# A change to a kernel

A Trainium2 kernel in raw Bass. Each change is traced through the code before it is run; then its result is given, and at the end why.

## The inputs

The reference program's inputs, by name, type and shape:

~~~text
x: float32 [64, 128, 128]
adj: float32 [64, 128, 128]
L0_gnn_epsilon: float32 []
L0_gnn_W1: float32 [128, 512]
L0_gnn_b1: float32 [512]
L0_gnn_rms_weight: float32 [512]
L0_gnn_W2: float32 [512, 128]
L0_gnn_b2: float32 [128]
L1_gnn_w_se: float32 [3, 128]
L1_gnn_b_se: float32 [3]
L1_gnn_conv1_w: float32 [128, 128, 1]
L1_gnn_bn1_g: float32 [128]
L1_gnn_bn1_b: float32 [128]
L1_gnn_bn1_m: float32 [128]
L1_gnn_bn1_v: float32 [128]
L1_gnn_conv2_w: float32 [128, 128, 17]
L1_gnn_bn2_g: float32 [128]
L1_gnn_bn2_b: float32 [128]
L1_gnn_bn2_m: float32 [128]
L1_gnn_bn2_v: float32 [128]
L1_gnn_w_msg: float32 [128, 128]
L1_gnn_b_msg: float32 [128]
L1_gnn_w_ih: float32 [384, 256]
L1_gnn_b_ih: float32 [384]
L1_gnn_w_hh: float32 [384, 128]
L1_gnn_b_hh: float32 [384]
~~~

## The kernel

This version passes the check below. Parts that the changes do not touch are left out, as marked.

~~~python
from contextlib import ExitStack
import numpy as np
import concourse.bass as bass
from concourse import mybir
from concourse.alu_op_type import AluOpType as ALU
F32 = mybir.dt.float32
F32R = mybir.dt.float32r
ACT = mybir.ActivationFunctionType
P = 128
GRAPHS = 64
PER = 4
T = PER * P
NG = GRAPHS // PER
HC = 4
TAPS = 17
HALF = TAPS // 2
PH = P // 2
PADDED = PH + 4
P1_COLS = PH + 2
LN_EPS, RMS_EPS, BN_EPS = 1e-5, 1e-6, 1e-5
SEEDS = 3
LOOP_FIRST, LOOP_END = 2, 12
W_COLS = {"w1": HC * P, "conv1": P, "msg": P, "se": P, "hh": 3 * P, "w2": HC * P, "ih": 6 * P, "conv2": TAPS * P,
          "conv2_pairs": (TAPS - 1) * P // 2}
W_AT = {}
for _name in W_COLS:
    W_AT[_name] = sum(W_COLS[n] for n in W_AT)
W_TOTAL = sum(W_COLS.values())
V_NAMES = (["b1_0", "b1_1", "b1_2", "b1_3", "rms_0", "rms_1", "rms_2", "rms_3", "b2", "bse",
            "bn1_g", "bn2_g", "bn1_b", "bn2_b", "bn1_m", "bn2_m", "bn1_v", "bn2_v",
            "bih_r", "bih_z", "bih_n", "bhh_r", "bhh_z", "bhh_n"])
V_AT = {n: i for i, n in enumerate(V_NAMES)}
def build(nc, x_nodes, x_feats, adj_t, weights, vectors, b_msg, epsilon, out):
    with ExitStack() as ctx:
        def sb(name, shape, dt=F32):
            return ctx.enter_context(nc.sbuf_tensor(name, shape, dt))
        def sem(name):
            return ctx.enter_context(nc.semaphore(name))
        w_hi = sb("w_hi", [P, W_TOTAL], F32R)
        w_lo = sb("w_lo", [P, W_TOTAL], F32R)
        late_tiles = sb("late_tiles", [P, 15, T])
        assert W_TOTAL <= 15 * T
        w_raw = late_tiles[:].rearrange("p i t -> p (i t)")[:, 0:W_TOTAL]
# ... lines 44 to 46 left out
        vec = sb("vec", [P, len(V_NAMES)])
        b_msg_sb = sb("b_msg_sb", [P, PER, P])
        eps_col = sb("eps_col", [P, 1])
        eye = sb("eye", [P, P])
        eps_eye = sb("eps_eye", [P, PER, P])
        ones = sb("ones", [P, P], F32R)
        mean_col = sb("mean_col", [P, 1])
        minus_half = sb("minus_half", [P, PER])
        hb_bias = sb("hb_bias", [P, HC])
        bn_scale = sb("bn_scale", [P, 2])
        bn2_minus = sb("bn2_minus", [P, 1])
        bn_root = sb("bn_root", [P, 2])
        bn_inv = sb("bn_inv", [P, 2])
        bn_ms = sb("bn_ms", [P, 2])
        bn_bias = sb("bn_bias", [P, 2])
        gate_sum = sb("gate_sum", [P, 2])
        gate_bias = sb("gate_bias", [P, 2])
        x_in = sb("x_in", [P, 2, PER, P])
        adj_in = sb("adj_in", [P, 2, PER, P])
# ... lines 66 to 87 left out
        silu_hi = sb("silu_hi", [P, HC, T], F32R)
# ... lines 89 to 112 left out
        bank = [ctx.enter_context(nc.psum_tensor(f"bank{i}", [P, T], F32)) for i in range(8)]
        conv2_p0, conv2_p2 = bank[0][:, 0:PER * PH], bank[0][:, PER * PH:T]
        conv2_p1 = bank[2][:, 0:PER * P1_COLS]
# ... lines 116 to 118 left out
        rms_ps = r_ps = bank[4]
        z_ps, hn_ps, in_ps = bank[5], bank[6], bank[7]
        w1_ps = [bank[3], bank[5], bank[6], bank[7]]
        raw_loaded = [sem(f"raw_loaded{i}") for i in range(3)]
        small_loaded = sem("small_loaded")
        split_hi, split_lo_first, split_lo_rest = sem("split_hi"), sem("split_lo_first"), sem("split_lo_rest")
        const_ready, eye_zeroed, eye_ready = sem("const_ready"), sem("eye_zeroed"), sem("eye_ready")
        prep, root_ready = sem("prep"), sem("root_ready")
        x_loaded = [sem(f"x_loaded{i}") for i in range(2)]
        adj_loaded = [sem(f"adj_loaded{i}") for i in range(2)]
        xT_loaded = [sem(f"xT_loaded{i}") for i in range(2)]
# ... lines 130 to 146 left out
        w2_done, x1_ready, x1_nodes_done = sem("w2_done"), sem("x1_ready"), sem("x1_nodes_done")
        stats2_ready, moments2_ready, var2_ready = sem("stats2_ready"), sem("moments2_ready"), sem("var2_ready")
        rstd2_ready, shift2_ready, h2_nodes_ready = sem("rstd2_ready"), sem("shift2_ready"), sem("h2_nodes_ready")
        pairs_ready = sem("pairs_ready")
        h2_done, h2_ready, h2_hi_ready, h2_lo_ready = sem("h2_done"), sem("h2_ready"), sem("h2_hi_ready"), sem("h2_lo_ready")
        conv1_done, c1_ready, c1_hi_ready, c1_lo_ready = sem("conv1_done"), sem("c1_ready"), sem("c1_hi_ready"), sem("c1_lo_ready")
        seed_done, dist_ops_ready, dist_done, a_ready = sem("seed_done"), sem("dist_ops_ready"), sem("dist_done"), sem("a_ready")
# ... lines 154 to 157 left out
        p1_done, p1_ready, mix_ready, even_part_ready = sem("p1_done"), sem("p1_ready"), sem("mix_ready"), sem("even_part_ready")
# ... lines 159 to 165 left out
        def need(eng, semaphore, groups):
            if type(groups) is int:
                if groups <= 0:
                    return
                groups = min(groups, NG)
            eng.wait_ge(semaphore, groups)
        def need_load(eng, semaphores, g, parity):
            eng.wait_ge(semaphores[parity], g * 8 + (16 - 8 * parity))
        def steps(eng, step, first=-3, last=NG):
            for t in range(first, LOOP_FIRST):
                step(t, t % 2)
            with eng.Fori(LOOP_FIRST, LOOP_END, 2) as t:
                for k in range(2):
                    step(t + k if k else t, (LOOP_FIRST + k) % 2)
            for t in range(LOOP_END, last + 1):
                step(t, t % 2)
        def has(t, lag):
            return type(t) is not int or 0 <= t + lag < NG
        def w(part, name, block):
            at = W_AT[name] + block * P
            return part[:, at:at + P]
        def bias(name):
            return vec[:, V_AT[name]:V_AT[name] + 1]
        def cols(name, n):
            return vec[:, V_AT[name]:V_AT[name] + n]
        def graph(j):
            return slice(j * P, (j + 1) * P)
        LOTS = [slice(0, W_AT["ih"]), slice(W_AT["ih"], W_AT["conv2"]), slice(W_AT["conv2"], W_TOTAL)]
        block = ctx.enter_context(nc.Block())
        @block.sync
        def _(sp):
            def load_x(g, parity):
                need(sp, h1_ready, g - 1)
                sp.dma_start(x_in[:, parity], x_nodes[g]).then_inc(x_loaded[parity], 16)
                need(sp, adj_eps_ready, g - 1)
                sp.dma_start(adj_in[:, parity], adj_t[g]).then_inc(adj_loaded[parity], 16)
            def load_xT(g, parity):
                need(sp, x1_ready, g - 1)
                sp.dma_start(xT_in[:, parity], x_feats[g]).then_inc(xT_loaded[parity], 16)
            def load_mask(g, parity):
                need(sp, a_ready, g - 1)
                sp.dma_start(mask_in[:, parity], adj_t[g]).then_inc(mask_loaded[parity], 16)
            def store(g):
                need(sp, out_ready, g + 1)
                sp.dma_start(out[g], out_sb).then_inc(stored, 16)
            def load_weights(lot):
                at = slice(LOTS[lot].start, min(LOTS[lot].stop, weights.shape[1]))
                sp.dma_start(w_raw[:, at], weights[:, at]).then_inc(raw_loaded[lot], 16)
            sp.dma_start(vec[:], vectors).then_inc(small_loaded, 16)
            sp.dma_start(eps_col[:], epsilon.partition_broadcast(P)).then_inc(small_loaded, 16)
            sp.dma_start(b_msg_sb[:], b_msg.partition_broadcast(P)).then_inc(small_loaded, 16)
            load_x(0, 0)
            load_weights(0)
            load_weights(2)
            load_weights(1)
            load_x(1, 1)
            load_xT(0, 0)
            load_xT(1, 1)
            def step(t, parity):
                if has(t, 4) and not (type(t) is int and t + 4 < 2):
                    load_x(t + 4, parity)
                if has(t, 2) and not (type(t) is int and t + 2 < 2):
                    load_xT(t + 2, parity)
                if has(t, 1):
                    load_mask(t + 1, 1 - parity)
                if has(t, -1):
                    store(t - 1)
            for t in range(-2, 1):
                step(t, t % 2)
            with sp.Fori(1, 11, 2) as t:
                for k in range(2):
                    step(t + k if k else t, (1 + k) % 2)
            for t in range(11, NG + 1):
                step(t, t % 2)
            sp.wait_ge(stored, 16 * NG)
        @block.tensor
        def _(pe):
# ... lines 243 to 245 left out
            def with_high(out_ps, name, block_, hi, first):
                nc.tensor.matmul(out_ps, w(w_hi, name, block_), hi, start=first, stop=False)
                nc.tensor.matmul(out_ps, w(w_lo, name, block_), hi, start=False, stop=False)
            def with_low(out_ps, name, block_, lo, last):
                return nc.tensor.matmul(out_ps, w(w_hi, name, block_), lo, start=False, stop=last)
            def conv1(g):
                need(pe, h2_hi_ready, g + 1)
                with_high(conv1_ps[:], "conv1", 0, h2_hi[:], True)
                need(pe, h2_lo_ready, g + 1)
                with_low(conv1_ps[:], "conv1", 0, h2_lo[:], True).then_inc(conv1_done, 1)
            def seeds(g):
                need(pe, ms_eps_ready, g + 2)
                exact(seed_ps[:], "se", 0, h2_hi[:], h2_lo[:], True, True).then_inc(seed_done, 1)
            def messages(g):
                for j in range(PER):
                    ps = msg_ps[:, graph(j)]
                    nc.tensor.matmul(ps, h2_hi[:, graph(j)], w(w_hi, "msg", 0), start=True, stop=False)
                    nc.tensor.matmul(ps, h2_hi[:, graph(j)], w(w_lo, "msg", 0), start=False, stop=False)
                    last = nc.tensor.matmul(ps, h2_lo[:, graph(j)], w(w_hi, "msg", 0), start=False, stop=True)
                last.then_inc(msg_done, 1)
            def aggregate(g):
                need(pe, h1_ready, g + 1)
                need(pe, adj_eps_ready, g + 1)
                need(pe, c1_ready, g - 1)
                for j in range(PER):
                    last = nc.tensor.matmul(agg_ps[:, graph(j)], h1[:, j], adj_eps[:, j], start=True, stop=True)
                last.then_inc(agg_done, 1)
            def rms_rows(g):
                need(pe, diag_ready, g + 1)
                need(pe, tanh_r_ready, g - 1)
                nc.tensor.matmul(rms_ps[:], ones[:], diag_hi[:].rearrange("p g n -> p (g n)"), start=True, stop=False)
                nc.tensor.matmul(rms_ps[:], ones[:], diag_lo[:].rearrange("p g n -> p (g n)"), start=False,
                                 stop=True).then_inc(rms_done, 1)
            def w1(g):
                need(pe, agg_hi_ready, g + 1)
                need(pe, agg_lo_ready, g + 1)
                for c, (semaphore, groups) in enumerate(((msg_sum_ready, g - 1), (tanh_z_ready, g - 2),
                                                         (gh_n_ready, g - 2), (n_in_ready, g - 2))):
                    need(pe, semaphore, groups)
                    exact(w1_ps[c][:], "w1", c, agg_hi[:], agg_lo[:], True, True).then_inc(w1_done[c], 1)
# ... lines 286 to 293 left out
            def half_conv(out_ps, width, phase, tap_blocks, parts):
                n_taps = len(tap_blocks)
                order = sorted(range(n_taps), key=lambda k: abs(k - HALF // 2))
                for k in order[parts]:
                    s = k - HALF // 2
                    a = max(0, -s) & ~1
                    b = width if k == order[0] else min(width, (PH - s + 1) & ~1)
                    hi, lo = (c[:, phase, :, a + s + 1:b + s + 1] for c in (c1_hi, c1_lo))
                    last = exact(out_ps[:, :, a:b], *tap_blocks[k], hi, lo, k == order[0], k == order[-1])
                return last
            even_taps = [("conv2", 2 * a) for a in range(HALF + 1)]
            odd_taps = [("conv2", 2 * a + 1) for a in range(HALF)]
            pair_taps = [("conv2_pairs", a) for a in range(HALF)] + [("conv2", TAPS - 1)]
            def conv2_p1_product(g):
                need(pe, c1_hi_ready, g + 1)
                need(pe, c1_lo_ready, g + 1)
                need(pe, dist_ops_ready, g + 1)
                half_conv(conv2_p1.rearrange("p (g n) -> p g n", g=PER), P1_COLS, 0, odd_taps,
                          slice(None)).then_inc(p1_done, 1)
            def conv2_p0_product(g):
                need(pe, conv_sum_ready, g)
                half_conv(conv2_p0.rearrange("p (g n) -> p g n", g=PER), PH, 1, even_taps, slice(None))
            def conv2_p2_product(g, parts):
                need(pe, c1_sum_hi_ready, g + 1)
                need(pe, c1_sum_lo_ready, g + 1)
                return half_conv(conv2_p2.rearrange("p (g n) -> p g n", g=PER), PH, 2, pair_taps, parts)
            def w2(g, c):
                if c == 0:
                    need(pe, p1_ready, g)
                need(pe, silu_hi_ready[c], g + 1)
                need(pe, silu_lo_ready[c], g + 1)
                last = exact(w2_ps[:], "w2", c, silu_hi[:, c], silu_lo[:, c], c == 0, c == HC - 1)
                if c == HC - 1:
                    last.then_inc(w2_done, 1)
# ... lines 328 to 335 left out
            def x1_by_nodes(g, parity):
                need(pe, x1_ready, g + 1)
                need(pe, exp_ready, g)
                for j in range(PER):
                    last = nc.tensor.transpose(x1_nodes_ps[:, graph(j)], x1[:, parity, graph(j)], eye[:])
                last.then_inc(x1_nodes_done, 1)
            def mean_squares(g):
                need(pe, sq_sum_ready, g + 1)
                need(pe, x1_ready, g)
                for j in range(PER):
                    last = nc.tensor.matmul(ms_ps[:, j:j + 1], sq[:, 0, graph(j)], mean_col[:], start=True, stop=True)
                last.then_inc(ms_done, 1)
            def h2_by_features(g):
                need(pe, h2_nodes_ready, g + 1)
                need(pe, nmp_hi_ready, g)
                need(pe, nmp_lo_ready, g)
                for j in range(PER):
                    last = nc.tensor.transpose(h2_ps[:, graph(j)], h2_nodes[:, j], eye[:])
                last.then_inc(h2_done, 1)
            def gates_early(g):
# ... lines 356 to 364 left out
                exact(z_ps[:], "ih", 4, nmp_hi[:], nmp_lo[:], False, False)
                exact(hn_ps[:], "hh", 2, h2_hi[:], h2_lo[:], True, True).then_inc(hn_done, 1)
                exact(in_ps[:], "ih", 5, nmp_hi[:], nmp_lo[:], True, False)
            def gates_late(g):
                need(pe, xc_hi_ready, g + 1)
                with_high(r_ps[:], "ih", 0, xc_hi[:], False)
                need(pe, xc_lo_ready, g + 1)
                with_low(r_ps[:], "ih", 0, xc_lo[:], True).then_inc(r_done, 1)
                exact(z_ps[:], "ih", 1, xc_hi[:], xc_lo[:], False, True).then_inc(z_done, 1)
                exact(in_ps[:], "ih", 2, xc_hi[:], xc_lo[:], False, True).then_inc(in_done, 1)
            def step(t, parity):
                if has(t, 0):
                    if type(t) is int and t == 0:
                        pe.wait_ge(split_hi, 3)
                        pe.wait_ge(split_lo_rest, 2)
                    conv1(t)
                    seeds(t)
                    messages(t)
                if has(t, 2):
                    if type(t) is int and t == -2:
                        pe.wait_ge(eye_ready, 1)
                        pe.wait_ge(const_ready, 1)
                    aggregate(t + 2)
                    if type(t) is int and t == -2:
                        pe.wait_ge(split_hi, 1)
                        pe.wait_ge(split_lo_first, 1)
                        pe.wait_ge(small_loaded, 48)
                if has(t, 1):
                    rms_rows(t + 1)
                if has(t, 0):
                    conv2_p1_product(t)
                    distances(t)
                if has(t, 2):
                    w1(t + 2)
                if has(t, 0):
                    conv2_p0_product(t)
                if has(t, 1):
                    w2(t + 1, 0)
                    w2(t + 1, 1)
                if has(t, 0):
                    gather(t)
                if has(t, 1):
                    w2(t + 1, 2)
                    w2(t + 1, 3)
                if has(t, 0):
                    conv2_p2_product(t, slice(0, 6))
                if has(t, 1):
                    x1_by_nodes(t + 1, 1 - parity)
                if has(t, 0):
                    conv2_p2_product(t, slice(6, None)).then_inc(conv2_done, 1)
                if has(t, 0):
                    gates_early(t)
                if has(t, 2):
                    mean_squares(t + 2)
                if has(t, 1):
                    h2_by_features(t + 1)
                if has(t, 0):
                    gates_late(t)
            steps(pe, step)
        @block.scalar
        def _(act):
            act.wait_ge(prep, 1)
            nc.scalar.activation(bn_root[:], bn_root[:], ACT.Sqrt).then_inc(root_ready, 1)
            def split_high(lot):
                act.wait_ge(raw_loaded[lot], 16)
                if lot == 2:
                    act.wait_ge(pairs_ready, 1)
                nc.scalar.copy(w_hi[:, LOTS[lot]], w_raw[:, LOTS[lot]]).then_inc(split_hi, 1)
            for lot in range(3):
                split_high(lot)
            act.wait_ge(prep, 10)
            def r_and_z(g):
                need(act, r_done, g + 1)
                need(act, r_gh_ready, g)
                nc.scalar.activation(tanh_r, r_ps[:], ACT.Tanh, bias=gate_bias[:, 0:1], scale=0.5).then_inc(tanh_r_ready, 1)
                need(act, hn_done, g + 1)
                nc.scalar.activation(gh_n, hn_ps[:], ACT.Identity, bias=bias("bhh_n")).then_inc(gh_n_ready, 1)
                need(act, z_done, g + 1)
                need(act, z_part_ready, g)
                nc.scalar.activation(tanh_z, z_ps[:], ACT.Tanh, bias=gate_bias[:, 1:2], scale=0.5).then_inc(tanh_z_ready, 1)
            def n_of(g):
                need(act, n_in_ready, g + 1)
# ... lines 447 to 472 left out
            def silu_tanh(g, chunks):
                for c in chunks:
                    need(act, v_ready[c], g + 1)
                    need(act, silu_ready[(c + 2) % HC], g + (1 if c >= 2 else 0))
                    nc.scalar.activation(tanh_v[:, c % 2], v[:, c % 2], ACT.Tanh).then_inc(tanh_ready[c], 1)
# ... lines 478 to 490 left out
            def layernorm1_relu(g, parity):
                need(act, shift1_ready, g + 1)
                need(act, agg_done, g)
                for j in range(PER):
                    last = nc.scalar.activation(h1[:, j], x_in[:, parity, j], ACT.Relu, bias=shift1[:, j:j + 1],
                                                scale=rstd1[:, j:j + 1])
                last.then_inc(h1_ready, 1)
            def gathered_high(g):
                need(act, nmp_done, g + 1)
                need(act, in_done, g)
                nc.scalar.copy(nmp_hi[:], nmp_ps[:]).then_inc(nmp_hi_ready, 1)
            def layernorm2_relu(g):
                need(act, shift2_ready, g + 1)
                need(act, h2_done, g)
                for j in range(PER):
                    last = nc.scalar.activation(h2_nodes[:, j], x1_nodes_ps[:, graph(j)], ACT.Relu,
                                                bias=shift2[:, j:j + 1], scale=rstd2[:, j:j + 1])
                last.then_inc(h2_nodes_ready, 1)
# ... lines 509 to 518 left out
            def step(t, parity):
                if has(t, -1):
                    r_and_z(t - 1)
                if has(t, 0):
                    conv1_relu(t)
                    distance_operands(t)
                if has(t, -1):
                    n_of(t - 1)
                if has(t, 2):
                    aggregate_high(t + 2)
                if has(t, 1):
                    silu_tanh(t + 1, (0, 1))
                if has(t, 0):
                    p1_scaled(t)
                if has(t, 1):
                    silu_tanh(t + 1, (2,))
                if has(t, 0):
                    exponential(t)
                if has(t, 1):
                    silu_tanh(t + 1, (3,))
                if has(t, 2):
                    hidden(t + 2, parity)
                if has(t, 0):
                    gathered_high(t)
                if has(t, 3):
                    layernorm1_relu(t + 3, 1 - parity)
                if has(t, 1):
                    layernorm2_relu(t + 1)
                if has(t, 0):
                    conv2_high(t)
                if has(t, 1):
                    h2_full(t + 1, 1 - parity)
            steps(act, step)
        @block.vector
        def _(dve):
            done = [0]
            def chained(ins):
                done[0] += 1
                ins.then_inc(prep, 1)
                dve.wait_ge(prep, done[0])
            for phase in range(3):
                for c in (c1_hi, c1_lo):
# ... lines 561 to 563 left out
            nc.vector.memset(dist_r[32:64], -0.5)
            nc.vector.memset(mean_col[:], 1.0 / (HC * P))
            nc.vector.memset(minus_half[:], -0.5)
            nc.vector.memset(ones[:].bitcast(F32), 1.0).then_inc(const_ready, 1)
            dve.wait_ge(small_loaded, 48)
            chained(nc.vector.tensor_scalar(bn_root[:], cols("bn1_v", 2), BN_EPS, None, ALU.add))
            chained(nc.vector.tensor_scalar(cols("rms_0", HC), cols("rms_0", HC), 0.5, None, ALU.mult))
            chained(nc.vector.tensor_tensor(hb_bias[:], cols("b1_0", HC), cols("rms_0", HC), ALU.mult))
            chained(nc.vector.tensor_tensor(gate_sum[:], cols("bih_r", 2), cols("bhh_r", 2), ALU.add))
            chained(nc.vector.tensor_scalar(gate_bias[:], gate_sum[:], 0.5, None, ALU.mult))
            dve.wait_ge(root_ready, 1)
            chained(nc.vector.reciprocal(bn_inv[:], bn_root[:]))
            chained(nc.vector.tensor_tensor(bn_scale[:], bn_inv[:], cols("bn1_g", 2), ALU.mult))
            chained(nc.vector.tensor_tensor(bn_ms[:], bn_scale[:], cols("bn1_m", 2), ALU.mult))
            chained(nc.vector.tensor_tensor(bn_bias[:], cols("bn1_b", 2), bn_ms[:], ALU.subtract))
            chained(nc.vector.tensor_scalar(bn2_minus[:], bn_scale[:, 1:2], -1.0, None, ALU.mult))
            def split_low_first():
                dve.wait_ge(split_hi, 1)
                nc.vector.tensor_tensor(w_lo[:, LOTS[0]], w_raw[:, LOTS[0]], w_hi[:, LOTS[0]].bitcast(F32),
                                        ALU.subtract).then_inc(split_lo_first, 1)
            def reset_and_input(g):
                need(dve, tanh_r_ready, g + 1)
                need(dve, gh_n_ready, g + 1)
                need(dve, n_in_ready, g)
                nc.vector.scalar_tensor_tensor(r_gh, tanh_r, 1.0, gh_n, ALU.add, ALU.mult).then_inc(r_gh_ready, 1)
                need(dve, r_gh_ready, g + 1)
                need(dve, in_done, g + 1)
                need(dve, n_ready, g)
                nc.vector.scalar_tensor_tensor(n_in, r_gh, 0.5, in_ps[:], ALU.mult, ALU.add).then_inc(n_in_ready, 1)
            def interior(padded, a, b):
                return padded[:, a:b].rearrange("p ph g i -> p (ph g) i")[:, :, 1:PH + 1]
# ... lines 595 to 618 left out
            def aggregate_low(g):
                need(dve, agg_hi_ready, g + 1)
                nc.vector.tensor_tensor(agg_lo[:], agg_ps[:], agg_hi[:].bitcast(F32), ALU.subtract).then_inc(agg_lo_ready, 1)
# ... lines 622 to 649 left out
            def layernorm1_stats(g, parity):
                need_load(dve, x_loaded, g, parity)
                for j in range(PER):
                    last = nc.vector.bn_stats(stats1[:, j], x_in[:, parity, j])
                last.then_inc(stats1_ready, 1)
# ... lines 655 to 663 left out
            def layernorm1_shift(g):
                need(dve, rstd1_ready, g + 1)
                need(dve, h1_ready, g)
                nc.vector.scalar_tensor_tensor(shift1[:], moments1[:, :, 0], -1.0, rstd1[:], ALU.mult, ALU.mult).then_inc(shift1_ready, 1)
            def gathered_low(g):
                need(dve, nmp_hi_ready, g + 1)
                nc.vector.tensor_tensor(nmp_lo[:], nmp_ps[:], nmp_hi[:].bitcast(F32), ALU.subtract).then_inc(nmp_lo_ready, 1)
# ... lines 671 to 680 left out
            def layernorm2_stats(g):
                need(dve, x1_nodes_done, g + 1)
                for j in range(PER):
                    last = nc.vector.bn_stats(stats2[:, j], x1_nodes_ps[:, graph(j)])
                last.then_inc(stats2_ready, 1)
# ... lines 686 to 698 left out
            def rms_diagonals(g):
                need(dve, rms_ready, g + 1)
                need(dve, diag_ready, g)
                nc.vector.tensor_copy(rms_hi[:], rms[:]).then_inc(rms_hi_ready, 1)
                need(dve, rms_hi_ready, g + 1)
                nc.vector.tensor_tensor(rms_lo[:], rms[:], rms_hi[:].bitcast(F32), ALU.subtract).then_inc(rms_lo_ready, 1)
                need(dve, rms_done, g)
                for j in range(PER):
                    nc.vector.tensor_scalar(diag_hi[:, j], eye[:], rms_hi[:, j:j + 1].bitcast(F32), None, ALU.mult)
                need(dve, rms_lo_ready, g + 1)
                for j in range(PER):
                    last = nc.vector.tensor_scalar(diag_lo[:, j], eye[:], rms_lo[:, j:j + 1].bitcast(F32), None, ALU.mult)
                last.then_inc(diag_ready, 1)
            def conv2_relu(g):
# ... lines 713 to 724 left out
                need(dve, xc_lo_ready, g)
                nc.vector.tensor_scalar(xc, conv_sum, bn_bias[:, 1:2], 0.0, ALU.add, ALU.max).then_inc(xc_ready, 1)
            def conv2_low(g):
                need(dve, xc_ready, g + 1)
                need(dve, xc_hi_ready, g + 1)
                nc.vector.tensor_tensor(xc_lo[:], xc, xc_hi[:].bitcast(F32), ALU.subtract).then_inc(xc_lo_ready, 1)
            def h2_low(g, parity):
                need(dve, h2_ready, g + 1)
                need(dve, hn_done, g)
                nc.vector.tensor_tensor(h2_lo[:], h2[:, parity], h2_hi[:].bitcast(F32), ALU.subtract).then_inc(h2_lo_ready, 1)
            def step(t, parity):
                if type(t) is int and t == -2:
                    split_low_first()
                    dve.wait_ge(eye_ready, 1)
                if has(t, -1):
                    reset_and_input(t - 1)
                if has(t, 0):
                    conv1_split(t)
                    message_relu(t)
                if has(t, 2):
                    aggregate_low(t + 2)
                if has(t, 0):
                    conv1_sum_split(t)
                if has(t, 1):
                    v_of(t + 1, 1 - parity, 0)
                    v_of(t + 1, 1 - parity, 1)
                    silu_of(t + 1, 0)
                    v_of(t + 1, 1 - parity, 2)
                    silu_of(t + 1, 1)
                    v_of(t + 1, 1 - parity, 3)
                    silu_of(t + 1, 2)
                    silu_of(t + 1, 3)
                if has(t, 0):
                    masked(t, parity)
                if has(t, 3):
                    layernorm1_stats(t + 3, 1 - parity)
                    layernorm1_moments(t + 3)
                if has(t, -1):
                    state(t - 1)
                if has(t, 1):
                    residual1(t + 1, 1 - parity)
                if has(t, 0):
                    gathered_low(t)
                if has(t, 3):
                    layernorm1_shift(t + 3)
                if has(t, 1):
                    layernorm2_stats(t + 1)
                    layernorm2_moments(t + 1)
                if has(t, 1):
                    layernorm2_shift(t + 1)
                if has(t, 0):
                    conv2_relu(t)
                if has(t, 2):
                    mean_square_eps(t + 2)
                if has(t, 0):
                    conv2_low(t)
                if has(t, 1):
                    h2_low(t + 1, 1 - parity)
                if has(t, 2):
                    rms_diagonals(t + 2)
            steps(dve, step)
        @block.gpsimd
        def _(pool):
            nc.gpsimd.memset(eye[:], 0.0).then_inc(eye_zeroed, 1)
            pool.wait_ge(eye_zeroed, 1)
            nc.gpsimd.affine_select(out=eye[:], in_=eye[:], compare_op=ALU.not_equal, fill=1.0, base=0,
                                    pattern=[[-1, P]], channel_multiplier=1).then_inc(eye_ready, 1)
            pool.wait_ge(eye_ready, 1)
            pool.wait_ge(small_loaded, 48)
            for j in range(PER):
                last = nc.gpsimd.tensor_scalar(eps_eye[:, j], eye[:], eps_col[:, 0:1], None, ALU.mult)
            last.then_inc(eye_zeroed, 1)
            pool.wait_ge(eye_zeroed, 2)
            pool.wait_ge(const_ready, 1)
            def pair_weights():
                pool.wait_ge(raw_loaded[2], 16)
                taps = w_raw[:, W_AT["conv2"]:W_AT["conv2"] + 2 * HALF * P].rearrange("p (a two n) -> p a two n", two=2, n=P)
                pairs = w_raw[:, W_AT["conv2_pairs"]:W_TOTAL].rearrange("p (a n) -> p a n", n=P)
                nc.gpsimd.tensor_tensor(pairs, taps[:, :, 0], taps[:, :, 1], ALU.add).then_inc(pairs_ready, 1)
            def split_low(lot):
                pool.wait_ge(split_hi, lot + 1)
                nc.gpsimd.tensor_tensor(w_lo[:, LOTS[lot]], w_raw[:, LOTS[lot]], w_hi[:, LOTS[lot]].bitcast(F32),
                                        ALU.subtract).then_inc(split_lo_rest, 1)
            def blend_inputs(g, parity):
                need(pool, n_ready, g + 1)
                need(pool, z_part_ready, g)
                nc.gpsimd.tensor_tensor(h_minus_n, h2[:, parity], n_gate, ALU.subtract).then_inc(h_minus_n_ready, 1)
                need(pool, out_ready, g)
                nc.gpsimd.tensor_tensor(x1_plus_n, x1[:, parity], n_gate, ALU.add).then_inc(x1_plus_n_ready, 1)
            def conv2_mix(g, parity):
                need(pool, p1_ready, g + 1)
                need(pool, conv_sum_ready, g)
                h = h2[:, parity].rearrange("p (g i ph) -> p g i ph", g=PER, ph=2)
                nc.gpsimd.tensor_tensor(mix_even[:], h[:, :, :, 0], p1[:, :, 0:PH], ALU.subtract)
                nc.gpsimd.tensor_tensor(mix_odd[:], h[:, :, :, 1], p1[:, :, 1:PH + 1], ALU.add).then_inc(mix_ready, 1)
# ... lines 820 to 824 left out
            def square_sum(g):
                need(pool, sq_ready[1], g + 1)
                nc.gpsimd.tensor_tensor(sq[:, 0], sq[:, 0], sq[:, 1], ALU.add)
                need(pool, sq_ready[3], g + 1)
                nc.gpsimd.tensor_tensor(sq[:, 2], sq[:, 2], sq[:, 3], ALU.add).then_inc(sq_pairs, 1)
                need(pool, sq_pairs, g + 1)
                nc.gpsimd.tensor_tensor(sq[:, 0], sq[:, 0], sq[:, 2], ALU.add).then_inc(sq_sum_ready, 1)
            def rstd1_of(g):
                need(pool, var1_ready, g + 1)
                need(pool, h1_ready, g)
                nc.gpsimd.tensor_tensor(rstd1[:], var1[:], minus_half[:], ALU.pow).then_inc(rstd1_ready, 1)
            def adjacency_eps(g, parity):
                need_load(pool, adj_loaded, g, parity)
                need(pool, agg_done, g)
                nc.gpsimd.tensor_tensor(adj_eps[:], adj_in[:, parity], eps_eye[:], ALU.add).then_inc(adj_eps_ready, 1)
            def rms_of(g):
                need(pool, ms_eps_ready, g + 1)
                need(pool, diag_ready, g)
                nc.gpsimd.tensor_tensor(rms[:], ms_eps[:], minus_half[:], ALU.pow).then_inc(rms_ready, 1)
            def rstd2_of(g):
                need(pool, var2_ready, g + 1)
                need(pool, h2_nodes_ready, g)
                nc.gpsimd.tensor_tensor(rstd2[:], var2[:], minus_half[:], ALU.pow).then_inc(rstd2_ready, 1)
            def step(t, parity):
                if has(t, -1):
                    blend_inputs(t - 1, 1 - parity)
                if has(t, 1):
                    silu_low(t + 1)
                if has(t, 0):
                    conv2_mix(t, parity)
                if has(t, 3):
                    rstd1_of(t + 3)
                if has(t, 2):
                    square_sum(t + 2)
                if has(t, 1):
                    rstd2_of(t + 1)
                if has(t, 2):
                    rms_of(t + 2)
                if has(t, 3):
                    adjacency_eps(t + 3, 1 - parity)
                if type(t) is int and t == -3:
                    pair_weights()
                    split_low(1)
                if type(t) is int and t == -2:
                    split_low(2)
            steps(pool, step)
def kernel(x, adj, **p):
    import concourse.bacc as bacc
# ... lines 873 to 883 left out
    parts = {
        "w1": arr["L0_gnn_W1"],
        "conv1": g1("conv1_w")[:, :, 0].T,
        "msg": g1("w_msg").T,
        "se": w_se,
        "hh": g1("w_hh").T,
# ... lines 890 to 893 left out
    weights = np.concatenate([parts[n] for n in W_COLS if n in parts], axis=1)
# ... lines 895 to 904 left out
    inputs = {
# ... lines 906 to 910 left out
        "b_msg": np.ascontiguousarray(np.tile(g1("b_msg"), PER)),
# ... lines 912 to 914 left out
    args = [nc.dram_tensor(n, a.shape, mybir.dt.from_np(a.dtype), kind="ExternalInput").ap() for n, a in inputs.items()]
    out = nc.dram_tensor("out", (NG, P, T), F32, kind="ExternalOutput").ap()
# ... lines 917 to 921 left out
~~~

## The check

Each version is built for the chip and then run in the instruction-level simulator with its race detector on. The run must end, and the outputs must be finite and agree with the reference within bounds. A version can fail by a data race, a semaphore race, a deadlock, NaN or inf, wrong values, a read of memory that it has not written, or a refusal by the build. The simulator fills memory that was never written with NaN and refuses most reads of bytes that still belong to an earlier tile.

## Change 1, to the kernel above

~~~diff
--- before.py
+++ after.py
@@ -20,6 +20,7 @@
 LN_EPS, RMS_EPS, BN_EPS = 1e-5, 1e-6, 1e-5
 SEEDS = 3
 LOOP_FIRST, LOOP_END = 2, 12
+WARM_UP = 16
 W_COLS = {"w1": HC * P, "conv1": P, "msg": P, "se": P, "hh": 3 * P, "w2": HC * P, "ih": 6 * P, "conv2": TAPS * P,
           "conv2_pairs": (TAPS - 1) * P // 2}
 W_AT = {}
@@ -56,6 +57,7 @@
         bn_scale = sb("bn_scale", [P, 2])
         bn2_minus = sb("bn2_minus", [P, 1])
         bn_root = sb("bn_root", [P, 2])
+        table_use = sb("table_use", [P, 2])
         bn_inv = sb("bn_inv", [P, 2])
         bn_ms = sb("bn_ms", [P, 2])
         bn_bias = sb("bn_bias", [P, 2])
@@ -119,10 +121,13 @@
         rms_ps = r_ps = bank[4]
         z_ps, hn_ps, in_ps = bank[5], bank[6], bank[7]
         w1_ps = [bank[3], bank[5], bank[6], bank[7]]
-        raw_loaded = [sem(f"raw_loaded{i}") for i in range(3)]
-        small_loaded = sem("small_loaded")
-        split_hi, split_lo_first, split_lo_rest = sem("split_hi"), sem("split_lo_first"), sem("split_lo_rest")
+        LOTS = ("w1", "layer1", "ih", "conv2", "pairs")
+        raw_ready = {lot: sem(f"raw_{lot}_ready") for lot in LOTS}
+        hi_ready = {lot: sem(f"hi_{lot}_ready") for lot in LOTS}
+        lo_ready = {lot: sem(f"lo_{lot}_ready") for lot in LOTS}
+        small_loaded, b_msg_loaded = sem("small_loaded"), sem("b_msg_loaded")
         const_ready, eye_zeroed, eye_ready = sem("const_ready"), sem("eye_zeroed"), sem("eye_ready")
+        eps_eye_ready = sem("eps_eye_ready")
         prep, root_ready = sem("prep"), sem("root_ready")
         x_loaded = [sem(f"x_loaded{i}") for i in range(2)]
         adj_loaded = [sem(f"adj_loaded{i}") for i in range(2)]
@@ -147,7 +152,6 @@
         w2_done, x1_ready, x1_nodes_done = sem("w2_done"), sem("x1_ready"), sem("x1_nodes_done")
         stats2_ready, moments2_ready, var2_ready = sem("stats2_ready"), sem("moments2_ready"), sem("var2_ready")
         rstd2_ready, shift2_ready, h2_nodes_ready = sem("rstd2_ready"), sem("shift2_ready"), sem("h2_nodes_ready")
-        pairs_ready = sem("pairs_ready")
         h2_done, h2_ready, h2_hi_ready, h2_lo_ready = sem("h2_done"), sem("h2_ready"), sem("h2_hi_ready"), sem("h2_lo_ready")
         conv1_done, c1_ready, c1_hi_ready, c1_lo_ready = sem("conv1_done"), sem("c1_ready"), sem("c1_hi_ready"), sem("c1_lo_ready")
         seed_done, dist_ops_ready, dist_done, a_ready = sem("seed_done"), sem("dist_ops_ready"), sem("dist_done"), sem("a_ready")
@@ -190,7 +194,8 @@
             return vec[:, V_AT[name]:V_AT[name] + n]
         def graph(j):
             return slice(j * P, (j + 1) * P)
-        LOTS = [slice(0, W_AT["ih"]), slice(W_AT["ih"], W_AT["conv2"]), slice(W_AT["conv2"], W_TOTAL)]
+        lot_ends = [W_AT["conv1"], W_AT["ih"], W_AT["conv2"], W_AT["conv2_pairs"], W_TOTAL]
+        lot_cols = {lot: slice(a, b) for lot, a, b in zip(LOTS, [0] + lot_ends, lot_ends)}
         block = ctx.enter_context(nc.Block())
         @block.sync
         def _(sp):
@@ -209,16 +214,18 @@
                 need(sp, out_ready, g + 1)
                 sp.dma_start(out[g], out_sb).then_inc(stored, 16)
             def load_weights(lot):
-                at = slice(LOTS[lot].start, min(LOTS[lot].stop, weights.shape[1]))
-                sp.dma_start(w_raw[:, at], weights[:, at]).then_inc(raw_loaded[lot], 16)
+                at = lot_cols[lot]
+                sp.dma_start(w_raw[:, at], weights[:, at]).then_inc(raw_ready[lot], 16)
+            sp.dma_start(x_in[:, 0], x_nodes[0]).then_inc(x_loaded[0], 16)
             sp.dma_start(vec[:], vectors).then_inc(small_loaded, 16)
             sp.dma_start(eps_col[:], epsilon.partition_broadcast(P)).then_inc(small_loaded, 16)
-            sp.dma_start(b_msg_sb[:], b_msg.partition_broadcast(P)).then_inc(small_loaded, 16)
-            load_x(0, 0)
-            load_weights(0)
-            load_weights(2)
-            load_weights(1)
+            load_weights("w1")
+            sp.dma_start(adj_in[:, 0], adj_t[0]).then_inc(adj_loaded[0], 16)
             load_x(1, 1)
+            load_weights("layer1")
+            load_weights("conv2")
+            sp.dma_start(b_msg_sb[:], b_msg.partition_broadcast(P)).then_inc(b_msg_loaded, 16)
+            load_weights("ih")
             load_xT(0, 0)
             load_xT(1, 1)
             def step(t, parity):
@@ -248,6 +255,9 @@
                 nc.tensor.matmul(out_ps, w(w_lo, name, block_), hi, start=False, stop=False)
             def with_low(out_ps, name, block_, lo, last):
                 return nc.tensor.matmul(out_ps, w(w_hi, name, block_), lo, start=False, stop=last)
+            def weights_split(lot):
+                pe.wait_ge(hi_ready[lot], 1)
+                pe.wait_ge(lo_ready[lot], 1)
             def conv1(g):
                 need(pe, h2_hi_ready, g + 1)
                 with_high(conv1_ps[:], "conv1", 0, h2_hi[:], True)
@@ -304,12 +314,12 @@
             even_taps = [("conv2", 2 * a) for a in range(HALF + 1)]
             odd_taps = [("conv2", 2 * a + 1) for a in range(HALF)]
             pair_taps = [("conv2_pairs", a) for a in range(HALF)] + [("conv2", TAPS - 1)]
-            def conv2_p1_product(g):
+            def conv2_p1_product(g, parts):
                 need(pe, c1_hi_ready, g + 1)
                 need(pe, c1_lo_ready, g + 1)
                 need(pe, dist_ops_ready, g + 1)
-                half_conv(conv2_p1.rearrange("p (g n) -> p g n", g=PER), P1_COLS, 0, odd_taps,
-                          slice(None)).then_inc(p1_done, 1)
+                return half_conv(conv2_p1.rearrange("p (g n) -> p g n", g=PER), P1_COLS, 0, odd_taps,
+                                 parts)
             def conv2_p0_product(g):
                 need(pe, conv_sum_ready, g)
                 half_conv(conv2_p0.rearrange("p (g n) -> p g n", g=PER), PH, 1, even_taps, slice(None))
@@ -375,8 +385,7 @@
             def step(t, parity):
                 if has(t, 0):
                     if type(t) is int and t == 0:
-                        pe.wait_ge(split_hi, 3)
-                        pe.wait_ge(split_lo_rest, 2)
+                        weights_split("conv2")
                     conv1(t)
                     seeds(t)
                     messages(t)
@@ -386,19 +395,21 @@
                         pe.wait_ge(const_ready, 1)
                     aggregate(t + 2)
                     if type(t) is int and t == -2:
-                        pe.wait_ge(split_hi, 1)
-                        pe.wait_ge(split_lo_first, 1)
-                        pe.wait_ge(small_loaded, 48)
+                        weights_split("w1")
+                if has(t, 0):
+                    conv2_p1_product(t, slice(0, 3))
                 if has(t, 1):
                     rms_rows(t + 1)
                 if has(t, 0):
-                    conv2_p1_product(t)
+                    conv2_p1_product(t, slice(3, None)).then_inc(p1_done, 1)
                     distances(t)
                 if has(t, 2):
                     w1(t + 2)
                 if has(t, 0):
                     conv2_p0_product(t)
                 if has(t, 1):
+                    if type(t) is int and t == -1:
+                        weights_split("layer1")
                     w2(t + 1, 0)
                     w2(t + 1, 1)
                 if has(t, 0):
@@ -407,6 +418,9 @@
                     w2(t + 1, 2)
                     w2(t + 1, 3)
                 if has(t, 0):
+                    if type(t) is int and t == 0:
+                        weights_split("pairs")
+                        weights_split("ih")
                     conv2_p2_product(t, slice(0, 6))
                 if has(t, 1):
                     x1_by_nodes(t + 1, 1 - parity)
@@ -414,25 +428,27 @@
                     conv2_p2_product(t, slice(6, None)).then_inc(conv2_done, 1)
                 if has(t, 0):
                     gates_early(t)
-                if has(t, 2):
+                if has(t, 2) and not (type(t) is int and t == -1):
                     mean_squares(t + 2)
                 if has(t, 1):
                     h2_by_features(t + 1)
+                if type(t) is int and t == -1:
+                    mean_squares(t + 2)
                 if has(t, 0):
                     gates_late(t)
+            pe.wait_ge(const_ready, 1)
+            for _ in range(WARM_UP):
+                nc.tensor.matmul(bank[0][:], ones[:], silu_hi[:, 0], start=True, stop=True)
             steps(pe, step)
         @block.scalar
         def _(act):
             act.wait_ge(prep, 1)
             nc.scalar.activation(bn_root[:], bn_root[:], ACT.Sqrt).then_inc(root_ready, 1)
+            nc.scalar.activation(table_use[:], bn_root[:], ACT.Tanh)
             def split_high(lot):
-                act.wait_ge(raw_loaded[lot], 16)
-                if lot == 2:
-                    act.wait_ge(pairs_ready, 1)
-                nc.scalar.copy(w_hi[:, LOTS[lot]], w_raw[:, LOTS[lot]]).then_inc(split_hi, 1)
-            for lot in range(3):
-                split_high(lot)
-            act.wait_ge(prep, 10)
+                act.wait_ge(raw_ready[lot], 16 if lot != "pairs" else 1)
+                nc.scalar.copy(w_hi[:, lot_cols[lot]], w_raw[:, lot_cols[lot]]).then_inc(hi_ready[lot], 1)
+            split_high("w1")
             def r_and_z(g):
                 need(act, r_done, g + 1)
                 need(act, r_gh_ready, g)
@@ -537,11 +553,18 @@
                 if has(t, 1):
                     silu_tanh(t + 1, (3,))
                 if has(t, 2):
+                    if type(t) is int and t == -2:
+                        act.wait_ge(prep, 10)
                     hidden(t + 2, parity)
                 if has(t, 0):
                     gathered_high(t)
                 if has(t, 3):
                     layernorm1_relu(t + 3, 1 - parity)
+                if type(t) is int and t == -3:
+                    split_high("layer1")
+                if type(t) is int and t == -2:
+                    split_high("ih")
+                    split_high("pairs")
                 if has(t, 1):
                     layernorm2_relu(t + 1)
                 if has(t, 0):
@@ -564,23 +587,33 @@
             nc.vector.memset(dist_r[32:64], -0.5)
             nc.vector.memset(mean_col[:], 1.0 / (HC * P))
             nc.vector.memset(minus_half[:], -0.5)
+            nc.vector.memset(silu_hi[:, 0].bitcast(F32), 0.0)
             nc.vector.memset(ones[:].bitcast(F32), 1.0).then_inc(const_ready, 1)
-            dve.wait_ge(small_loaded, 48)
+            dve.wait_ge(small_loaded, 32)
             chained(nc.vector.tensor_scalar(bn_root[:], cols("bn1_v", 2), BN_EPS, None, ALU.add))
-            chained(nc.vector.tensor_scalar(cols("rms_0", HC), cols("rms_0", HC), 0.5, None, ALU.mult))
-            chained(nc.vector.tensor_tensor(hb_bias[:], cols("b1_0", HC), cols("rms_0", HC), ALU.mult))
-            chained(nc.vector.tensor_tensor(gate_sum[:], cols("bih_r", 2), cols("bhh_r", 2), ALU.add))
-            chained(nc.vector.tensor_scalar(gate_bias[:], gate_sum[:], 0.5, None, ALU.mult))
-            dve.wait_ge(root_ready, 1)
-            chained(nc.vector.reciprocal(bn_inv[:], bn_root[:]))
-            chained(nc.vector.tensor_tensor(bn_scale[:], bn_inv[:], cols("bn1_g", 2), ALU.mult))
-            chained(nc.vector.tensor_tensor(bn_ms[:], bn_scale[:], cols("bn1_m", 2), ALU.mult))
-            chained(nc.vector.tensor_tensor(bn_bias[:], cols("bn1_b", 2), bn_ms[:], ALU.subtract))
-            chained(nc.vector.tensor_scalar(bn2_minus[:], bn_scale[:, 1:2], -1.0, None, ALU.mult))
-            def split_low_first():
-                dve.wait_ge(split_hi, 1)
-                nc.vector.tensor_tensor(w_lo[:, LOTS[0]], w_raw[:, LOTS[0]], w_hi[:, LOTS[0]].bitcast(F32),
-                                        ALU.subtract).then_inc(split_lo_first, 1)
+            def derived_vectors():
+                chained(nc.vector.tensor_scalar(cols("rms_0", HC), cols("rms_0", HC), 0.5, None, ALU.mult))
+                chained(nc.vector.tensor_tensor(hb_bias[:], cols("b1_0", HC), cols("rms_0", HC), ALU.mult))
+                chained(nc.vector.tensor_tensor(gate_sum[:], cols("bih_r", 2), cols("bhh_r", 2), ALU.add))
+                chained(nc.vector.tensor_scalar(gate_bias[:], gate_sum[:], 0.5, None, ALU.mult))
+                dve.wait_ge(root_ready, 1)
+                chained(nc.vector.reciprocal(bn_inv[:], bn_root[:]))
+                chained(nc.vector.tensor_tensor(bn_scale[:], bn_inv[:], cols("bn1_g", 2), ALU.mult))
+                chained(nc.vector.tensor_tensor(bn_ms[:], bn_scale[:], cols("bn1_m", 2), ALU.mult))
+                chained(nc.vector.tensor_tensor(bn_bias[:], cols("bn1_b", 2), bn_ms[:], ALU.subtract))
+                chained(nc.vector.tensor_scalar(bn2_minus[:], bn_scale[:, 1:2], -1.0, None, ALU.mult))
+            def epsilon_identity():
+                dve.wait_ge(eye_ready, 1)
+                for j in range(PER):
+                    last = nc.vector.tensor_scalar(eps_eye[:, j], eye[:], eps_col[:, 0:1], None, ALU.mult)
+                last.then_inc(eps_eye_ready, 1)
+            def split_low(lot):
+                dve.wait_ge(hi_ready[lot], 1)
+                nc.vector.tensor_tensor(w_lo[:, lot_cols[lot]], w_raw[:, lot_cols[lot]], w_hi[:, lot_cols[lot]].bitcast(F32),
+                                        ALU.subtract).then_inc(lo_ready[lot], 1)
+            def split_high(lot):
+                dve.wait_ge(raw_ready[lot], 16)
+                nc.vector.tensor_copy(w_hi[:, lot_cols[lot]], w_raw[:, lot_cols[lot]]).then_inc(hi_ready[lot], 1)
             def reset_and_input(g):
                 need(dve, tanh_r_ready, g + 1)
                 need(dve, gh_n_ready, g + 1)
@@ -733,13 +766,15 @@
                 need(dve, hn_done, g)
                 nc.vector.tensor_tensor(h2_lo[:], h2[:, parity], h2_hi[:].bitcast(F32), ALU.subtract).then_inc(h2_lo_ready, 1)
             def step(t, parity):
-                if type(t) is int and t == -2:
-                    split_low_first()
-                    dve.wait_ge(eye_ready, 1)
+                if type(t) is int and t == 0:
+                    dve.wait_ge(b_msg_loaded, 16)
                 if has(t, -1):
                     reset_and_input(t - 1)
                 if has(t, 0):
                     conv1_split(t)
+                if has(t, 1) and not (type(t) is int and t == -1):
+                    rms_diagonals(t + 1)
+                if has(t, 0):
                     message_relu(t)
                 if has(t, 2):
                     aggregate_low(t + 2)
@@ -759,6 +794,9 @@
                 if has(t, 3):
                     layernorm1_stats(t + 3, 1 - parity)
                     layernorm1_moments(t + 3)
+                if type(t) is int and t == -3:
+                    epsilon_identity()
+                    derived_vectors()
                 if has(t, -1):
                     state(t - 1)
                 if has(t, 1):
@@ -767,6 +805,12 @@
                     gathered_low(t)
                 if has(t, 3):
                     layernorm1_shift(t + 3)
+                if type(t) is int and t == -3:
+                    split_low("w1")
+                if type(t) is int and t == -2:
+                    split_low("layer1")
+                    split_high("conv2")
+                    split_low("conv2")
                 if has(t, 1):
                     layernorm2_stats(t + 1)
                     layernorm2_moments(t + 1)
@@ -780,7 +824,7 @@
                     conv2_low(t)
                 if has(t, 1):
                     h2_low(t + 1, 1 - parity)
-                if has(t, 2):
+                if type(t) is int and t == -2:
                     rms_diagonals(t + 2)
             steps(dve, step)
         @block.gpsimd
@@ -789,22 +833,16 @@
             pool.wait_ge(eye_zeroed, 1)
             nc.gpsimd.affine_select(out=eye[:], in_=eye[:], compare_op=ALU.not_equal, fill=1.0, base=0,
                                     pattern=[[-1, P]], channel_multiplier=1).then_inc(eye_ready, 1)
-            pool.wait_ge(eye_ready, 1)
-            pool.wait_ge(small_loaded, 48)
-            for j in range(PER):
-                last = nc.gpsimd.tensor_scalar(eps_eye[:, j], eye[:], eps_col[:, 0:1], None, ALU.mult)
-            last.then_inc(eye_zeroed, 1)
-            pool.wait_ge(eye_zeroed, 2)
             pool.wait_ge(const_ready, 1)
             def pair_weights():
-                pool.wait_ge(raw_loaded[2], 16)
+                pool.wait_ge(raw_ready["conv2"], 16)
                 taps = w_raw[:, W_AT["conv2"]:W_AT["conv2"] + 2 * HALF * P].rearrange("p (a two n) -> p a two n", two=2, n=P)
                 pairs = w_raw[:, W_AT["conv2_pairs"]:W_TOTAL].rearrange("p (a n) -> p a n", n=P)
-                nc.gpsimd.tensor_tensor(pairs, taps[:, :, 0], taps[:, :, 1], ALU.add).then_inc(pairs_ready, 1)
+                nc.gpsimd.tensor_tensor(pairs, taps[:, :, 0], taps[:, :, 1], ALU.add).then_inc(raw_ready["pairs"], 1)
             def split_low(lot):
-                pool.wait_ge(split_hi, lot + 1)
-                nc.gpsimd.tensor_tensor(w_lo[:, LOTS[lot]], w_raw[:, LOTS[lot]], w_hi[:, LOTS[lot]].bitcast(F32),
-                                        ALU.subtract).then_inc(split_lo_rest, 1)
+                pool.wait_ge(hi_ready[lot], 1)
+                nc.gpsimd.tensor_tensor(w_lo[:, lot_cols[lot]], w_raw[:, lot_cols[lot]], w_hi[:, lot_cols[lot]].bitcast(F32),
+                                        ALU.subtract).then_inc(lo_ready[lot], 1)
             def blend_inputs(g, parity):
                 need(pool, n_ready, g + 1)
                 need(pool, z_part_ready, g)
@@ -854,19 +892,26 @@
                     conv2_mix(t, parity)
                 if has(t, 3):
                     rstd1_of(t + 3)
-                if has(t, 2):
+                filling = type(t) is int and t < 0
+                if has(t, 3) and filling:
+                    if t == -3:
+                        pool.wait_ge(eps_eye_ready, 1)
+                    adjacency_eps(t + 3, 1 - parity)
+                if has(t, 2) and not filling or type(t) is int and t == -2:
                     square_sum(t + 2)
                 if has(t, 1):
                     rstd2_of(t + 1)
+                if type(t) is int and t == -1:
+                    square_sum(t + 2)
                 if has(t, 2):
                     rms_of(t + 2)
-                if has(t, 3):
+                if has(t, 3) and not filling:
                     adjacency_eps(t + 3, 1 - parity)
-                if type(t) is int and t == -3:
+                if type(t) is int and t == -2:
                     pair_weights()
-                    split_low(1)
-                if type(t) is int and t == -2:
-                    split_low(2)
+                if type(t) is int and t == -1:
+                    split_low("ih")
+                    split_low("pairs")
             steps(pool, step)
 def kernel(x, adj, **p):
     import concourse.bacc as bacc
~~~

### Trace

1. Hunks in order.
- Constants: `WARM_UP = 16`; a new SBUF tile `table_use` [128, 2].
- Semaphores: `raw_ready`, `hi_ready`, `lo_ready` for five lots, `b_msg_loaded`, `eps_eye_ready`; the old split semaphores and `pairs_ready` go.
- `lot_cols`: five column ranges of `w_raw`, `w_hi`, `w_lo`.
- SP: start-up load order; `small_loaded` now covers two DMAs.
- PE: waits per lot; `conv2_p1_product` in two parts; `mean_squares` moved at t = -1; 16 warm-up matmuls into bank 0.
- ACT: an added Tanh after the Sqrt; `split_high` spread over steps; the wait for `prep` 10 moved.
- DVE: memset of `silu_hi[:, 0]`; `derived_vectors`, `epsilon_identity`, `split_low`, `split_high`; `rms_diagonals` moved a step later after the first graph.
- Pool: `eps_eye` work removed; adjacency, squares and splits reordered while filling.

2. Do the lots match the weights? Blocks are 4, 1, 1, 1, 3, 4, 6, 17, 8, in all 45, so `W_TOTAL` is 5760. The ends are 512, 1792, 2560, 4736 and 5760: w1; conv1 to w2; ih; conv2; pairs. The pairs lot is never loaded by DMA: Pool's `pair_weights` writes it after `raw_ready["conv2"]` is 16 and increments by 1, and ACT asks `16 if lot != "pairs" else 1`. The ranges and counts agree.

3. Is every lot split once and awaited before use? ACT makes high parts of w1, layer1, ih and pairs; DVE that of conv2. DVE makes low parts of w1, layer1 and conv2; Pool those of ih and pairs. PE waits for w1 at t = -2 before `w1(0)`, layer1 at t = -1 before `w2(0, 0)`, conv2 at t = 0, and pairs and ih before `conv2_p2_product(0, ...)`, ahead of `gates_early(0)`. DVE's conv2 low part follows `dve.wait_ge(hi_ready[lot], 1)` on its own high part. Closed by `weights_split`.

4. Could `w_raw`, which aliases `late_tiles`, be overwritten while still read? The last readers are Pool's low splits at t = -1, and PE waits on both `lo_ready` values before pair products at t = 0. Printed results such as `tanh_r` come after `r_done`, later on PE. The tile map and part of `conv2_relu` are left out, so an earlier writer there is not decided.

5. Small loads. `small_loaded` gets 16 from vec and 16 from eps_col, and DVE waits for 32, the full sum. `b_msg_sb` gets its own semaphore, awaited by DVE at t = 0 before `message_relu`. `eps_eye` is written by DVE after `eye_ready` and that wait; Pool waits `eps_eye_ready` before `adjacency_eps(0)`. PE's dropped wait on `small_loaded` guarded no operand of a printed matmul. These close.

6. The warm-up. Who writes `silu_hi[:, 0]` and `ones`? DVE memsets, the later carrying `const_ready`, and PE has `pe.wait_ge(const_ready, 1)`. Bank 0 is rewritten by PE in program order with start=True for the later conv products. Can the real `silu_hi` overwrite the operand early? It needs tanh from v, which needs `w1_done`, signalled by a matmul after the warm-up on PE; MATMULs complete in program order according to the Trainium skill's TensorE page. Operand widths are 128 by 512, one bank. It closes.

7. The added ACT instruction: `nc.scalar.activation(bn_root[:], bn_root[:], ACT.Sqrt).then_inc(root_ready, 1)` is followed at once by `nc.scalar.activation(table_use[:], bn_root[:], ACT.Tanh)`. The first writes `bn_root`, the second reads the same 8 bytes per partition. Is there a wait between? ACT waited only `prep` 1, which is for DVE's write before the Sqrt. `root_ready` is awaited by DVE (`dve.wait_ge(root_ready, 1)`), not by ACT. Does issue order suffice? The Trainium skill's VectorE page says that a same-engine read-after-write without a semaphore can be read stale, and it names a ScalarE accumulator output used as the next op's scale as a measured case. ScalarE's queue is strict FIFO, but that alone is no wait between the two. Neighbouring code waits in such places: `chained`, `need(dve, r_gh_ready, g + 1)`, `need(pool, sq_pairs, g + 1)`. Here nothing orders the write with the read. That `table_use` is never used does not order the pair.

8. Would it spoil values? `table_use` has no reader, so no output changes. It remains an unordered access pair, met near the start on every schedule.

9. The count of `prep`: one `chained` before, then 4 and 5 plus the reciprocal's place among those: rms, hb_bias, gate_sum, gate_bias; then inv, scale, ms, bias, minus, so 1 + 4 + 5 = 10. ACT waits 10 before `hidden(0)`. DVE's `derived_vectors` at t = -3 needs only `root_ready`, which ACT gives first. No cycle.

10. Fill order for deadlock. At t = -2 Pool runs `adjacency_eps(1)`, which needs `agg_done` 1 from `aggregate(0)`; then `square_sum(0)`, needing `hidden(0)`; `rms_of(0)`, needing PE `mean_squares(0)` and DVE, whose layer1 split needs ACT's split at t = -3; then `pair_weights`. ACT's pairs split waits for this only after `hidden(0)`. At t = -1 Pool does `rstd2_of(0)` before `square_sum(1)`, and PE does `h2_by_features(0)` before `mean_squares(1)`, the same order. No cycle on printed lines.

11. Moved `rms_diagonals`. DVE makes graph 0 at t = -2 and graph t + 1 at step t from 0. At t = 0, `rms_rows(1)` needs `diag_ready` 2, which comes after `conv1_split(0)`, fed by `conv1(0)`, earlier on PE. At t = 6, Pool's `rms_of(8)` needs `diag_ready` 8, from graph 7 on DVE in the same step. At t = 14, graph 15 is last. The split p1 group resumes in bank 2 after `rms_rows` in bank 4, so its partial sum stays. It closes.

12. Weighing. Waits, counts and fill order hold on the printed lines; unseen bank names and late tiles stay open. The one fault is step 7's Tanh, a read of `bn_root` after the Sqrt's write with no wait on the same engine, on every run and early. The forecast is that the race detector reports a data race on `bn_root`; the remaining doubt is whether it orders two ACT instructions by their queue alone.

Verdict before the run: it fails with a data race (chance of passing: 24 in 100).

### Result

The version failed with a data race.

~~~text
RaceCondition: Single-core race (core 0)
READ(bn_root) without proper synchronization with prior op WRITE(bn_root) which is Activation instruction #1, but this READ is only synchronized with Activation instructions through #0.
Prior Instruction I-2063 : ACT Activation wait:S[prep]>=1 out=[dt.float32@bn_root_set:[[2, 128], [1, 2]]] in=[dt.float32@bn_root_set:[[2, 128], [1, 2]], 0, 1, 0] func=ActivationFunctionType.Sqrt  update:S[root_ready]++1
Current Instruction I-2064 : ACT Activation out=[dt.float32@table_use_set:[[2, 128], [1, 2]]] in=[dt.float32@bn_root_set:[[2, 128], [1, 2]], 0, 1, 0] func=ActivationFunctionType.Tanh 
~~~

## Trying a fix

Step 7 found it: the message's WRITE is the Sqrt, Activation #1 (I-2063), and its READ is the Tanh into `table_use` (I-2064), synchronized only through #0. ACT has to wait for `root_ready` 1 between them. No other printed line repeats the slip.

~~~diff
--- before.py
+++ after.py
@@ -445,4 +445,5 @@
             act.wait_ge(prep, 1)
             nc.scalar.activation(bn_root[:], bn_root[:], ACT.Sqrt).then_inc(root_ready, 1)
+            act.wait_ge(root_ready, 1)
             nc.scalar.activation(table_use[:], bn_root[:], ACT.Tanh)
             def split_high(lot):
~~~

The Sqrt itself raises `root_ready`, so the new wait orders its write before the Tanh reads `bn_root`. It comes after the Sqrt in ACT's own stream and can add no cycle. The count stays 1, which DVE also awaits, and nothing lowers it. The remaining risk is a fault that the early race hid, such as a late tile written over `w_raw` while a split still reads it. A pass is likely. Chance of passing: 84 in 100.

The patched version passed the check.

The pass confirms that one wait on `root_ready`, raised by the Sqrt and never lowered, cures the fault; the patched version was not run on a chip. The Tanh into `table_use` keeps its early place and its operand. What goes is any overlap of the Tanh with the end of the Sqrt. The feared overwrite of `w_raw` did not show in the simulator.

## Why change 1 failed

A read on the engine that made the write still needs a wait or an explicit drain that orders it after that write; the message applies this rule, and the Trainium skill's VectorE page calls such reads unsafe. Before the change, the Sqrt's only printed reader was DVE's `reciprocal`, behind `dve.wait_ge(root_ready, 1)`. On a chip a stale value would reach only `table_use`, which no printed line reads, so the outputs would not change (not run).

The trace in hindsight. The forecast was right, and step 7 decided it. Recounted: 45 weight blocks make 5760 columns, `prep` reaches 1 + 4 + 5 = 10, and `rms_of(8)` needs `diag_ready` 8, which graph 7 supplies at t = 6. Step 4 left the `late_tiles` map open, step 6's chain from `w1_done` to `silu_hi` passes through left-out lines, and step 10 leans on the left-out `hidden` and `mean_square_eps`; the patched version keeps those parts and passes, so in the simulator they hold. The last doubt, whether ACT's queue alone orders the pair, is settled by the message: for this checker it does not.

To carry over. When an instruction is added, even only for a side effect such as an early use of an activation function, check that a wait or an explicit drain on its own engine orders it after the last write of each operand it reads, also where that engine made the write. The increment may come from the write itself or from a later compute instruction of the same engine, as `sq_pairs` does for `sq[:, 0]` on Pool. Queue order after the writer is not enough, even if the result is never used.
